# A change to a kernel

A Trainium2 kernel in raw Bass. Each change is traced through the code before it is run; then its result is given, and at the end why.

## The inputs

The reference program's inputs, by name, type and shape:

~~~text
x: float32 [4, 512, 256]
ctx_1024: float32 [4, 1024, 256]
L0_attn_Wq: float32 [256, 256]
L0_attn_bq: float32 [256]
L0_attn_Wk: float32 [256, 256]
L0_attn_bk: float32 [256]
L0_attn_Wv: float32 [256, 2048]
L0_attn_bv: float32 [2048]
L0_attn_gamma: float32 [256]
L0_attn_beta: float32 [256]
L0_xattn_Wq: float32 [256, 1024]
L0_xattn_Wk: float32 [256, 1024]
L0_xattn_Wv: float32 [256, 1024]
L0_xattn_Wo: float32 [1024, 256]
L0_ffn_router_w: float32 [8, 256]
L0_ffn_w1_w: float32 [8, 1024, 256]
L0_ffn_w1_b: float32 [8, 1024]
L0_ffn_w2_w: float32 [8, 256, 1024]
L0_ffn_w2_b: float32 [8, 256]
L0_ffn_wg_w: float32 [8, 1024, 256]
L0_ffn_wg_b: float32 [8, 1024]
L1_attn_W_qkv: float32 [256, 768]
L1_attn_qn_w: float32 [256]
L1_attn_kn_w: float32 [256]
L1_attn_W_out: float32 [256, 256]
L1_attn_b_out: float32 [256]
L1_xattn_Wv: float32 [16, 16]
L1_xattn_Wk: float32 [16, 16]
L1_xattn_Wq: float32 [16, 16]
L1_xattn_Wo: float32 [256, 256]
L1_xattn_bo: float32 [256]
L1_ffn_gate_w: float32 [16, 256]
L1_ffn_w_gate: float32 [16, 256, 128]
L1_ffn_w_up: float32 [16, 256, 128]
L1_ffn_w_down: float32 [16, 128, 256]
L1_ffn_sw_gate: float32 [256, 128]
L1_ffn_sw_up: float32 [256, 128]
L1_ffn_sw_down: float32 [128, 256]
~~~

## The kernel

This version passes the check below. Parts that the changes do not touch are left out, as marked.

~~~python
from contextlib import ExitStack
import numpy as np
import concourse.bass as bass
from concourse import mybir
F32 = mybir.dt.float32
F32R = mybir.dt.float32r
BF16 = mybir.dt.bfloat16
I32 = mybir.dt.int32
ALU = mybir.AluOpType
ACT = mybir.ActivationFunctionType
AX = mybir.AxisListType
P = 128
NT = 16
NB = 4
D = 256
S = 512
SX = 1024
# ... lines 18 to 20 left out
NBLK = (2 * NT * P + 8 * (BLK - 1)) // BLK
# ... lines 22 to 25 left out
    def wait_ge(self, sem, n):
        if n > self.met.get(sem.name, 0):
            self.met[sem.name] = n
            self.e.wait_ge(sem, n)
class Turns:
    def __init__(self, banks):
        self.banks, self.order, self.at = banks, [], {}
# ... lines 33 to 35 left out
    def bank(self, *use):
        return self.banks[self.at[use] % len(self.banks)]
# ... lines 38 to 40 left out
def program(nc, a, out):
    with ExitStack() as ctx:
        def sem(name):
            return ctx.enter_context(nc.semaphore(name))
# ... lines 45 to 47 left out
        def stage_sems(c, k, tag, names, skip=0):
            first = kept + k % 2 * set_n + skip
            assert skip + len(names.split()) <= set_n
            return {n: c.enter_context(nc.semaphore(f"{tag}_{n}", first + i)) for i, n in enumerate(names.split())}
# ... lines 52 to 59 left out
        def sbuf(c, name, shape, dt=F32):
            return c.enter_context(nc.sbuf_tensor(name, shape, dt))
# ... lines 62 to 65 left out
        PS = ctx.enter_context(nc.psum_tensor("PS", [P, 8, 512], F32))
        one_bank = [PS[:, i, :] for i in range(8)]
        x = sbuf(ctx, "x", [P, NT, D])
        xT = sbuf(ctx, "xT", [P, 2, NT * P])
# ... lines 70 to 91 left out
        def dve_norm(dve, j, b, dst=None):
# ... lines 93 to 98 left out
        def pe_turn(pe, j, b, h, bank, src=None):
# ... lines 100 to 107 left out
        def act_turn(act, j, b, h, bank, cols=None):
# ... lines 109 to 112 left out
            for k in range(2):
                if cols is None:
                    act.e.activation(o[:, k], v[:, k], ACT.Copy).then_inc(ln["xt"], 1)
                else:
                    act.e.activation(o[:, k], v[:, k], ACT.Identity, bias=cols[:, 1, k:k + 1],
                                     scale=cols[:, 0, k:k + 1]).then_inc(ln["xt"], 1)
        def attention(c, stage, tag, n, nh, nk, dvp, chunks, scale, group, n_out, zero, at, own):
# ... lines 120 to 122 left out
            T = nh * kt_n
# ... lines 124 to 126 left out
            KS = [sbuf(c, f"{tag}KS{i}", [P, len(chunks), nh, nk], F32R) for i in range(NBUF)]
            QS = [sbuf(c, f"{tag}QS{i}", [P, len(chunks), nh, S], F32R) for i in range(NBUF)]
            V = [sbuf(c, f"{tag}V{i}", [P, kt_n, nh // 2, 6 if wide_v else 5, dvp], F32R) for i in range(NBUF)]
# ... lines 130 to 134 left out
            Mx = [sbuf(c, f"{tag}Mx{i}", [P, nh, 4, halves]) for i in range(2)]
            Mq = [sbuf(c, f"{tag}Mq{i}", [P, 4, nh]) for i in range(2)]
            NMt = sbuf(c, f"{tag}NM", [32 + nh, S], F32R)
            NM = [NMt[0:nh, :], NMt[32:32 + nh, :]]
            stk, row = ([s[f"{w}{i}"] for i in range(k)] for w, k in (("stk", 3), ("row", 2)))
            n_stk, n_max = own["n_stk"], nh * 4 * halves
            ring = Turns(one_bank[0:3])
# ... lines 142 to 169 left out
            def pe_prog(pe):
                own["begin"]("pe", pe)
                for u, t in windows():
                    gt = u * T + t
                    if 0 <= u < n:
# ... lines 175 to 180 left out
                        for ci, (r0, r1) in enumerate(chunks):
                            rows = r1 if ci < last else 97
# ... lines 183 to 185 left out
                    for lag, src, low in ((LH, Ph, False), (LL, Pl, True)):
# ... lines 187 to 191 left out
                        ob = one_bank[6 + gh % 2]
# ... lines 193 to 213 left out
                    for name, v, i in side(u, t):
                        if name == "max":
                            h, qt, half = i // (4 * halves), i // halves % 4, i % halves
# ... lines 217 to 231 left out
            def act_prog(act):
                own["begin"]("act", act)
                for u, t in windows():
                    gt = u * T + t
                    if 0 <= u < n:
# ... lines 237 to 240 left out
                        bias = own["bias"](act, u, kt)
# ... lines 242 to 249 left out
                    if 0 <= gv < n * T and gv % kt_n == kt_n - 1:
                        v, h = gv // T, gv % T // kt_n
                        gh = v * nh + h
                        ob, rows = one_bank[6 + gh % 2], slice(dvp * h, dvp * h + dvp)
# ... lines 254 to 262 left out
            def dve_prog(dve):
                own["begin"]("dve", dve)
                dve.wait_ge(g["ident"], 16)
                for u, t in windows():
                    gt = u * T + t
# ... lines 268 to 274 left out
                    if not wide_v and 0 <= gv < n * T and gv % kt_n == kt_n - 1:
                        v, h = gv // T, gv % T // kt_n
                        gh, low, rows = v * nh + h, (0, 64)[h % 2], slice(32 * h, 32 * h + 32)
# ... lines 278 to 280 left out
                    for name, v, i in side(u, t):
                        if name == "max":
                            h, qt, half = i // (4 * halves), i // halves % 4, i % halves
# ... lines 284 to 287 left out
                                dve.e.tensor_reduce(o, bank, AX.X, ALU.max).then_inc(s["red"], 1)
# ... lines 289 to 302 left out
                            dve.e.tensor_scalar(NM[v % 2], ring.bank("turn", v, 0)[0:nh, :], -1.0, None,
                                                ALU.mult).then_inc(s["nm"], 1)
# ... lines 305 to 311 left out
                            dve.e.tensor_tensor(o, o, rr, ALU.mult).then_inc(s["rec"], 1)
                        else:
                            own["dve"](dve, k, name, v, i)
            def pool_prog(pool):
# ... lines 316 to 326 left out
                for u, t in windows():
                    gt = u * T + t
# ... lines 329 to 349 left out
        def l0_attention(c, w_x, cT_x):
# ... lines 351 to 356 left out
            wv = sbuf(c, "a_wv", [P, 2, 8 * D])
            bvb = sbuf(c, "a_bvb", [P, 8 * D])
            zt = sbuf(c, "zt", [P, NBLK * BLK * D // P // 16])
            ck = [sbuf(c, f"a_ck{i}", [P, S], F32R) for i in range(2)]
            cq = [sbuf(c, f"a_cq{i}", [P, S], F32R) for i in range(2)]
# ... lines 362 to 395 left out
            def pe(pe, k, name, u, i):
# ... lines 397 to 415 left out
                elif name == "ot" and hg:
                    half, g2 = i % 2, i // 2
# ... lines 418 to 426 left out
            def act(act, k, name, u, i):
                s, b, hg = k["s"], u // 2, u % 2
                if name in ("k", "q"):
                    dst, col, j = (ck, 3, 2 * u) if name == "k" else (cq, 2, 2 * u + 1)
# ... lines 431 to 433 left out
                    act.e.activation(dst[0][:], k["ring"].bank(name, u, i), ACT.Identity,
                                     bias=cols[:, col, hg:hg + 1]).then_inc(s["hi"], 1)
# ... lines 436 to 446 left out
            def dve(dve, k, name, u, i):
                s, b, hg = k["s"], u // 2, u % 2
                if name in ("klo", "qlo"):
                    dst, col, j = (ck, 3, 2 * u) if name == "klo" else (cq, 2, 2 * u + 1)
# ... lines 451 to 453 left out
                    dve.e.scalar_tensor_tensor(dst[1][:], k["ring"].bank(name[0], u, 0), cols[:, col, hg:hg + 1],
                                               dst[0][:].bitcast(F32), ALU.add, ALU.subtract).then_inc(s["lo"], 1)
# ... lines 456 to 458 left out
                    dve.e.tensor_tensor(vf[:], k["ring"].bank("v", u, 0).rearrange("p (t n) -> p t n", t=4),
                                        bvs[:, hg * P:(hg + 1) * P].unsqueeze(1).broadcast_to([P, 4, P]),
                                        ALU.add).then_inc(w["vb"], 1)
# ... lines 462 to 466 left out
                        dve.e.tensor_tensor(k["V"][u % 3][:, :, gg, 0:5:4, :], v[:, gg],
                                            k["V"][u % 3][:, :, gg, 1:4:2, :].bitcast(F32), ALU.subtract).then_inc(s["vlo"], 1)
                elif name == "ot" and hg:
                    half, g2 = i % 2, i // 2
# ... lines 471 to 476 left out
                        dve.e.tensor_tensor(xv, vw[:, :, gi, :], xv, ALU.add).then_inc(s["res"], 1)
# ... lines 478 to 505 left out
            def sp(sp, k, name, u, i):
                if name in ("klo", "qlo"):
                    s, src = k["s"], ck if name == "klo" else cq
                    dst, order = (k["KS"], (0, 0, 1)) if name == "klo" else (k["QS"], (0, 1, 0))
# ... lines 510 to 519 left out
            def put(t, *items):
                at.setdefault(t, []).extend(items)
# ... lines 522 to 540 left out
            once = {}
# ... lines 542 to 546 left out
            return attention(c, 0, "a", 8, 4, S, 32, [(0, 96)], 32 ** -0.5, 2, 2, False, at, dict(
                n_stk=24, n_vhi=2, n_zf=0, uses=uses, released=released, begin=begin, once=once, mask=None,
                bias=lambda act, u, kt: 0.0, pe=pe, act=act, dve=dve, pool=pool, sp=sp))
        def l0_cross(c, cT, w):
            wo = sbuf(c, "x_wo", [P, 8, D])
            ck = [sbuf(c, f"x_ck{i}", [P, SX], F32R) for i in range(2)]
            cq = [sbuf(c, f"x_cq{i}", [P, S], F32R) for i in range(2)]
            ind = sbuf(c, "x_ind", [P, 512], BF16)
            counts = sbuf(c, "x_sums", [P, 2, 8])
            ones = sbuf(c, "x_ones", [P, P], BF16)
# ... lines 557 to 643 left out
            def dve(dve, k, name, u, i):
# ... lines 645 to 649 left out
                elif name == "cnt" and hp == 0:
# ... lines 651 to 654 left out
                    dve.e.tensor_scalar(mb[b % 2][:, i * 512:(i + 1) * 512], k["ring"].bank("mb", u, i), 0.5, NEG,
                                        ALU.is_lt, ALU.mult).then_inc(xw["mb"], 1)
                    dve.e.tensor_copy(counts[:, :, i * 4:i * 4 + 4],
                                      k["ring"].bank("kb", u, i)[:, 0:8].rearrange("p (k q) -> p k q", k=2)).then_inc(xw["cnt"], 1)
                    if i == 1:
                        kv = kb[b % 2]
                        dve.wait_ge(xw["cnt"], 2 * b + 2)
                        dve.wait_ge(s["exp"], (u - 8) * k["T"])
                        dve.e.tensor_tensor(kv[:], counts[:, 0, :], counts[:, 1, :], ALU.add).then_inc(xw["kb"], 1)
                        dve.wait_ge(xw["kb"], 2 * b + 1)
                        dve.e.tensor_scalar(kv[:], kv[:], 0.5, NEG, ALU.is_lt, ALU.mult).then_inc(xw["kb"], 1)
                elif name in ("klo", "qlo"):
                    j = 3 * u + (i if name == "klo" else 2)
                    dve.wait_ge(s["hi"], j + 1)
                    if u > 0:
                        dve.wait_ge(k["stk"][(u - 1) % 3], 16 * 12 * ((u - 1) // 3 + 1))
                    r = slice(i * 512, i * 512 + 512)
                    hi, lo = (ck[0][:, r], ck[1][:, r]) if name == "klo" else (cq[0][:], cq[1][:])
                    dve.e.tensor_tensor(lo, k["ring"].bank(name[0], u, i), hi.bitcast(F32), ALU.subtract).then_inc(s["lo"], 1)
                elif name == "vlo":
                    dve.wait_ge(s["vhi"], 2 * u + i + 1)
                    dve.wait_ge(s["vl"], (u - 2) * k["T"])
                    v = k["ring"].bank("v", u, i).rearrange("p (q s c) -> p q s c", q=4, s=2)
                    vt = k["V"][u % 3][:, i * 4:i * 4 + 4, 0, :, :]
                    dve.e.tensor_tensor(vt[:, :, 3:6:2, :], v, vt[:, :, 0:3:2, :].bitcast(F32), ALU.subtract).then_inc(s["vlo"], 1)
                elif name == "wo" and hp % 2:
                    xv = x[:, 4 * b + i, :]
                    dve.wait_ge(s["ob"], 4 * (u // 2) + i + 1)
                    dve.e.tensor_tensor(xv, k["ring"].bank("wo", u, i)[:, 0:D], xv, ALU.add).then_inc(s["res"], 1)
                elif name == "st" and hp == 7:
                    dve.wait_ge(s["res"], 16 * (b + 1))
# ... lines 686 to 688 left out
            def mask(dve, s, u, i, half, bank, o):
                b = u // 8
                dve.wait_ge(xw["mb"], 2 * b + 2)
                dve.wait_ge(s["red"], 16 * u + i - 1)
                return dve.e.tensor_tensor_reduce(junk[i % 2][:], bank, mb[b % 2][:, half * 512:half * 512 + 512],
                                                  1.0, -3e38, ALU.add, ALU.max, o)
            def bias(act, u, kt):
# ... lines 696 to 700 left out
            def sp(sp, k, name, u, i):
                s = k["s"]
                if (name, i) in (("klo", 1), ("qlo", 0)):
                    key = name == "klo"
                    src, dst, order = (ck, k["KS"], (0, 0, 1)) if key else (cq, k["QS"], (0, 1, 0))
                    sp.wait_ge(s["lo"], 3 * u + (2 if key else 3))
                    sp.wait_ge(s["score"], (u - 2) * k["T"])
                    for h in range(2):
                        for (d, ch), j in zip(((0, 0), (64, 0), (0, 1)), order):
                            sp.e.dma_start(dst[u % 3][d:d + 64, ch, h, :].bitcast(F32),
                                           src[j][64 * h:64 * h + 64, :].bitcast(F32)).then_inc(k["stk"][u % 3], 16)
                elif (name, i) == ("vlo", 1):
                    sp.wait_ge(s["vm"], 2 * u + 2)
                    if u + 1 < k["n"]:
                        sp.e.dma_start(w[:], a["x_w"][(u + 1) % 8]).then_inc(xw["w"], 16)
                    if u % 8 == 7 and u // 8 + 1 < NB:
                        sp.e.dma_start(cT[:], a["ctxT"][u // 8 + 1]).then_inc(xw["c"], 16)
            at = {}
            def put(t, *items):
                at.setdefault(t, []).extend(items)
# ... lines 721 to 733 left out
            put(8, ("qlo", 2, 0))
# ... lines 735 to 738 left out
            for j in range(4):
                put(5 + j, ("rec", -1, j))
                put(7 + j, ("wo", -1, j))
            put(15, ("st", -1, 0))
            put(2, ("nr", -2, 0))
            put(14, ("tp", -2, 0))
            put(15, ("tp", -2, 1))
            return attention(c, 1, "x", 32, 2, SX, 64, [(0, 128), (0, 64)], 0.125, 2, 1, True, at, dict(
# ... lines 747 to 763 stand in the diff
            OT = [sbuf(c, f"y_OT{i}", [P, 4, S]) for i in range(2)]
            Mx = [sbuf(c, f"y_Mx{i}", [P, 4, 4, 2]) for i in range(2)]
            Mq = [sbuf(c, f"y_Mq{i}", [P, 4, 4]) for i in range(2)]
            NMt = sbuf(c, "y_NM", [36, S], F32R)
            NM = [NMt[0:4, :], NMt[32:36, :]]
            ring = Turns(one_bank[5:8])
            ob = one_bank[4]
            at = {t: [] for t in range(T)}
            for j in range(32):
                at[(j // 4 - 3) % T].append(("max", 2 if j < 12 else 1, j))
# ... lines 774 to 799 stand in the diff
            def side(u, t):
# ... lines 801 to 807 stand in the diff
                        o.append((name, v, i))
                return o
            for u, t in windows():
                for name, v, i in side(u, t):
                    if name in ("max", "turn", "k", "q", "v", "wo"):
                        ring.add(name, v, i)
                    elif name == "tp":
                        ring.add("tp", 20 + v // 4, i)
            def take(pe, *use):
                prev = ring.before(*use)
                if prev is not None:
                    name, v, i = prev
                    if name == "max":
                        pe.wait_ge(s["red"], 32 * v + i + 1)
# ... lines 822 to 828 stand in the diff
                        pe.wait_ge(s["res"], 4 * (v // 4) + i + 1)
                    elif name == "tp":
# ... lines 831 to 839 stand in the diff
            def values(pe, gv):
                if not 0 <= gv < n * T:
                    return
                v, kt = gv // T, gv % T
                if kt == 0:
                    pe.wait_ge(s["ev"], v)
                    pe.wait_ge(s["vc"], 2 * (v // 2) + 2)
                    pe.wait_ge(s["one"], 2)
                for h in range(4):
                    pe.wait_ge(s["exp"], 2 * gv + h // 2 + 1)
# ... lines 850 to 872 stand in the diff
                        values(pe, gt - 1)
# ... lines 874 to 885 stand in the diff
                            pe.wait_ge(s["mq"], v + 1)
                            for qt in range(4):
                                m = pe.e.transpose(bank[0:4, qt * P:(qt + 1) * P], Mq[v % 2][:, qt, :], ident[:])
# ... lines 889 to 903 stand in the diff
                                                start=True, stop=True)
                            m.then_inc(s["vm"], 1)
                        elif name == "wo":
                            bank = take(pe, "wo", v, j)
                            pe.wait_ge(s["mul"], v + 1)
                            for kk in range(4):
                                m = pe.e.matmul(bank[:, 0:D], OT[b % 2][:, kk, j * P:(j + 1) * P], wo[:, kk, :],
                                                start=kk == 0, stop=kk == 3)
                            m.then_inc(s["ob"], 1)
                        elif name == "tp":
                            pe_turn(pe, 20 + b, b, j, take(pe, "tp", 20 + b, j))
                        if at_i == halfway[0]:
                            values(pe, gt - 1)
            def act_prog(act):
                begin(act)
                for u, t in windows():
# ... lines 920 to 943 stand in the diff
                            act.wait_ge(s[f"den{v % 2}"], 16 * (v // 2))
                            act.e.activation(E[v % 2][:], ob, ACT.Copy).then_inc(s["ev"], 1)
                        elif name == "tp":
                            act_turn(act, 20 + v // 4, v // 4, j, ring.bank("tp", 20 + v // 4, j))
            def dve_prog(dve):
# ... lines 949 to 977 stand in the diff
                        elif name == "res":
                            xv = x[:, 4 * b + j, :]
                            dve.wait_ge(s["xb"], b + 1)
                            dve.wait_ge(s["ob"], 4 * b + j + 1)
                            dve.e.tensor_tensor(xv, ring.bank("wo", v, j)[:, 0:D], xv, ALU.add).then_inc(s["res"], 1)
                        elif name == "st":
                            dve.wait_ge(s["res"], 4 * (b + 1))
                            dve_stats(dve, 20 + b, b)
                        elif name == "nr":
                            dve_norm(dve, 20 + b, b)
            def pool_prog(pool):
# ... lines 989 to 998 stand in the diff
                            b = v // 4
# ... lines 1000 to 1005 stand in the diff
                            pool.wait_ge(s["ob"], 4 * (v // 4 - 1))
                            pool.e.tensor_tensor(OT[v // 4 % 2][:, v % 4, :], E[v % 2][:], R[v % 2][:], ALU.mult).then_inc(s["mul"], 1)
                        elif name == "st":
                            pool_rstd(pool, 20 + v // 4)
            def sp_prog(sp):
# ... lines 1011 to 1031 stand in the diff
                            sp.wait_ge(s[f"dc{v % 2}"], 16 * (v // 2))
                            sp.e.dma_start(yd[v % 2], E[v % 2][16:P:32, :]).then_inc(s[f"den{v % 2}"], 16)
                            sp.wait_ge(s[f"den{v % 2}"], 16 * (v // 2 + 1))
                            sp.wait_ge(s[f"dr{v % 2}"], 16 * (v // 2))
                            sp.e.dma_start(C[v % 2][:], yd[v % 2].rearrange("h (a n) -> (h a) n", n=16)).then_inc(s[f"dc{v % 2}"], 16)
                        elif name == "rec":
                            sp.wait_ge(s["rec"], v + 1)
                            sp.wait_ge(s[f"rb{v % 2}"], 16 * 4 * (v // 2))
                            sp.e.dma_start(yr[v % 2].rearrange("h (a n) -> (h a) n", n=16), C[v % 2][:]).then_inc(s[f"dr{v % 2}"], 16)
                            sp.wait_ge(s[f"dr{v % 2}"], 16 * (v // 2 + 1))
# ... lines 1042 to 1050 stand in the diff
            for t in range(NT):
                for k in range(2):
                    m = pe.e.matmul(bank[:, t * ne:(t + 1) * ne], xT[:, k, t * P:(t + 1) * P], w[:, k, :],
                                    start=k == 0, stop=k == 1)
            m.then_inc(done, 1)
        def l0_experts(c, wl, wy, posi, gab):
# ... lines 1057 to 1073 left out
            red = sbuf(c, "m_red", [P, 3, NT])
            M = sbuf(c, "m_M", [P, NT, 8])
# ... lines 1076 to 1084 left out
            thr, earlier, turn = cst[:, 0:8], cst[:, 8:72].rearrange("p (e f) -> p e f", e=8), cst[:, 72:72 + NBLK]
# ... lines 1086 to 1103 left out
            def pe_turned(pe, j):
                pe_take(pe, a_block(j))
                pe.wait_ge(m[f"xb{j % 3}"], 16 * (j // 3 + 1))
# ... lines 1107 to 1165 left out
            def act_prog(act):
# ... lines 1167 to 1169 left out
                act.e.activation(p8, p8, ACT.Exp).then_inc(m["pe"], 1)
                act.e.dma_start(wl["w"][:], a["l_w"]).then_inc(lw["w"], 16)
                act.e.dma_start(wl["wo"][:], a["l_wo"]).then_inc(lw["w"], 16)
                act.e.dma_start(wl["bd"][:], a["l_bd"]).then_inc(lw["w"], 16)
# ... lines 1174 to 1179 stand in the diff
                    act.wait_ge(m["gtp"], q + 1)
                    act.e.activation(gT[:, 4 * q:4 * q + 4, :], A[a_bias(q, 0) % 2][0:8, :].rearrange("p (t n) -> p t n", t=4),
                                     ACT.Copy).then_inc(m["gT"], 1)
                def yb(j):
                    for i in range(2):
# ... lines 1185 to 1187 left out
                        act.e.activation(YB[j % 2][:, i, :], V2[n % 2][:, 0:D], ACT.Copy).then_inc(m["y"], 1)
                for j in range(NBLK):
                    act.wait_ge(m[f"fb{j % 3}"], 16 * (j // 3 + 1))
                    for f in range(8):
# ... lines 1192 to 1194 left out
                        act.e.activation(G[n % 3][:], T2[n % 2][:, 0, 0:BLK], ACT.Gelu, bias=FB[j % 3][:, 0, f:f + 1]).then_inc(m["g"], 1)
# ... lines 1196 to 1198 left out
            def dve_prog(dve):
# ... lines 1200 to 1209 left out
                v.tensor_tensor(p8, lg, wide(red[:, 0, :], 8), ALU.subtract).then_inc(m["lg"], 1)
# ... lines 1211 to 1224 left out
                v.tensor_tensor(gates[:], M[:], p8, ALU.mult).then_inc(m["gate"], 1)
                src = M
                for r, sh in enumerate((1, 2, 4, 8)):
                    o = Mc[r % 2]
                    v.tensor_copy(o[:, 0:sh, :], src[:, 0:sh, :]).then_inc(m["scan"], 1)
                    v.tensor_tensor(o[:, sh:, :], src[:, sh:, :], src[:, 0:NT - sh, :], ALU.add).then_inc(m["scan"], 1)
                    dve.wait_ge(m["scan"], 2 * r + 2)
                    src = o
                v.tensor_tensor(low[:], src[:], M[:], ALU.subtract).then_inc(m["scan"], 1)
# ... lines 1234 to 1330 left out
        def l1_linear(c, wl, posi, gab):
            wqkv, wout, qkw, bo, bd = (wl[n] for n in ("w", "wo", "qkw", "bo", "bd"))
# ... lines 1333 to 1339 left out
            rec = sbuf(c, "l_rec", [P, 2, 2, 8])
# ... lines 1341 to 1375 left out
            order = [(0, False), (1, False), (2, False), (0, True), (3, False), (1, True), (2, True), (3, True)]
# ... lines 1377 to 1551 left out
                        dve.e.tensor_tensor(x[:, t, :], x[:, t, :], bo[:], ALU.add).then_inc(l["xb"], 1)
# ... lines 1553 to 1587 left out
        def l1_experts(c):
# ... lines 1589 to 1686 left out
            def dve_prog(dve):
# ... lines 1688 to 1706 left out
                v.tensor_tensor(sc[:], A[1][:, 0:NT * NE].rearrange("p (t e) -> p t e", e=NE),
                                xr[:].unsqueeze(2).broadcast_to([P, NT, NE]), ALU.mult).then_inc(s["lg"], 1)
# ... lines 1709 to 1725 left out
                def down(n):
                    e_, nb = steps[n]
                    for i in range(2):
                        dve.wait_ge(s["down"], 2 * n + i + 1)
                        for j in range(2):
                            t = 4 * nb + 2 * i + j
                            src = V2[(2 * n + i) % 2][:, j * D:(j + 1) * D]
                            dve.wait_ge(s["acc"], 16 * e_ - 15 + t)
                            if e_ < NE:
                                v.scalar_tensor_tensor(x[:, t, :], src, comb[:, t, e_:e_ + 1], x[:, t, :],
                                                       ALU.mult, ALU.add).then_inc(s["acc"], 1)
                            else:
                                v.tensor_tensor(x[:, t, :], src, x[:, t, :], ALU.add).then_inc(s["acc"], 1)
                dve.wait_ge(s["xsq"], NT)
                for n in range(len(steps)):
                    dve.wait_ge(s["g"], n + 1)
                    dve.wait_ge(s["down"], 2 * (n - 2))
                    v.tensor_tensor(H[n % 3][:], T2[n % 2][:, 1, :], G[n % 2][:], ALU.mult).then_inc(s["h"], 1)
# ... lines 1744 to 1750 left out
            def pool_prog(pool):
                begin(pool)
                def split_expert(e_):
                    pool.wait_ge(s["wh"], e_ + 1)
                    pool.wait_ge(s["up"], 4 * (e_ - 1))
                    pool.e.tensor_tensor(WP[e_ % 2][1][:], WG[e_ % 3][:], WP[e_ % 2][0][:].bitcast(F32),
                                         ALU.subtract).then_inc(s["wl"], 1)
                split_expert(0)
                pool.wait_ge(g["half"], 1)
# ... lines 1760 to 1767 left out
            def sp_prog(sp):
# ... lines 1769 to 1778 left out
                sp.wait_ge(s["o"], 16 * NB)
            return pe_prog, act_prog, dve_prog, pool_prog, sp_prog
        xw = sems("xp", "w c wo ones ind cm mb cnt kb")
        yw = sems("yp", "w c0 c1 bo xb")
# ... lines 1783 to 1785 left out
        with ExitStack() as c1:
            cT_x = sbuf(c1, "x_cT0", [P, 2, SX])
            w_x = sbuf(c1, "x_w", [P, 2, 3, P])
            with ExitStack() as c0:
                stages.append(l0_attention(c0, w_x, cT_x))
# ... lines 1791 to 1797 stand in the diff
                                                             ("bo", [P, D]), ("bd", [P, P + 8]))}
                m = stage_sems(c2, 2, "m", "rw cst rt lg pe chain M gate scan pm own pos posi gtp gT b2m b2x xtp xt up g h down y "
                                           "xb0 xb1 xb2 fb0 fb1 fb2 w0 w1 w2 v0 v1 v2 ys0 ys1")
                posi = sbuf(c2, "m_posi", [P, NT, 2], I32)
                gab = sbuf(c2, "m_gab", [P, 2, NT])
                with ExitStack() as c0:
                    stages.append(l0_experts(c0, wl, wy, posi, gab))
                with ExitStack() as c0:
                    stages.append(l1_linear(c0, wl, posi, gab))
            with ExitStack() as c0:
                stages.append(l1_cross(c0, wy))
# ... lines 1809 to 1836 left out
def layouts(i):
# ... lines 1838 to 1846 left out
    inter = lambda w: w.reshape(D, 64, 16).transpose(0, 2, 1).reshape(2, P, 8, P).transpose(2, 1, 0, 3)
    o["x_w"] = np.stack([wq, inter(f("L0_xattn_Wk")), inter(f("L0_xattn_Wv"))], 3)
    o["x_wo"] = kt(f("L0_xattn_Wo"))
    o["m_rw"] = kt(f("L0_ffn_router_w").T)
    up = lambda w: w.transpose(0, 2, 1).reshape(8, 2, P, 1024).transpose(0, 2, 1, 3)
    o["m_w1"] = np.stack([up(f("L0_ffn_wg_w")), up(f("L0_ffn_w1_w"))], 3)
    o["m_w2"] = f("L0_ffn_w2_w").transpose(0, 2, 1).reshape(8, 8, P, D).transpose(0, 2, 1, 3)
    o["m_fb"] = np.stack([f("L0_ffn_wg_b").reshape(8, 8, P), f("L0_ffn_w1_b").reshape(8, 8, P)], 1).transpose(0, 3, 1, 2)
    o["m_cst"] = np.concatenate([np.arange(8) * BLK, np.tril(np.ones((8, 8)), -1).ravel(), np.arange(NBLK)]).astype(np.float32)
    o["m_tri"] = np.stack([np.triu(np.ones((P, P), np.float32), 1), np.ones((P, P), np.float32)], 1)
    o["m_b2"] = f("L0_ffn_w2_b")
    o["l_w"], o["l_wo"] = kt(f("L1_attn_W_qkv")), kt(f("L1_attn_W_out"))
    o["l_qkw"] = np.concatenate([f("L1_attn_qn_w"), f("L1_attn_kn_w")])
# ... lines 1860 to 1872 stand in the diff
    o["y_bo"] = f("L1_xattn_bo")
    o["n_gw"] = f("L1_ffn_gate_w")
    ex = lambda w, s: np.concatenate([f(w), f(s)[None]], 0).reshape(17, 2, P, P).transpose(0, 2, 1, 3)
    o["n_w1"] = np.stack([ex("L1_ffn_w_gate", "L1_ffn_sw_gate"), ex("L1_ffn_w_up", "L1_ffn_sw_up")], 3)
    o["n_w2"] = np.concatenate([f("L1_ffn_w_down"), f("L1_ffn_sw_down")[None]], 0)
    return {k: np.ascontiguousarray(v) for k, v in o.items()}
# ... lines 1879 to 1890 left out
~~~

## The check

Each version is built for the chip and then run in the instruction-level simulator with its race detector on. The run must end, and the outputs must be finite and agree with the reference within bounds. A version can fail by a data race, a semaphore race, a deadlock, NaN or inf, wrong values, a read of memory that it has not written, or a refusal by the build. The simulator fills memory that was never written with NaN and refuses most reads of bytes that still belong to an earlier tile.

## Change 1, to the kernel above

~~~diff
--- before.py
+++ after.py
@@ -747,17 +747,16 @@
                 n_stk=12, n_vhi=2, n_zf=9, uses=uses, released=released, begin=begin, once={}, mask=mask, bias=bias,
                 pe=pe, act=act, dve=dve, pool=pool, sp=sp))
         def l1_cross(c, wy):
-            wo, bo, wqk, wv = wy["wo"], wy["bo"], wy["wqk"], wy["wv"]
+            wo, bo, wqk, wv, kone = wy["wo"], wy["bo"], wy["wqk"], wy["wv"], wy["kone"]
             cT = [wy["c0"], wy["c1"]]
-            n, T, NB3, scale = 16, 8, 3, 1.0 / 16
-            s = stage_sems(c, 4, "y", "proj hi lo vm vc one max red mq turn nm score exp pv ev rec mul ob res xb "
-                                      "stk0 stk1 stk2 row0 row1 den0 den1 dc0 dc1 dr0 dr1 rb0 rb1")
-            KS = [sbuf(c, f"y_KS{i}", [P, 4, SX], F32R) for i in range(NB3)]
-            QS = [sbuf(c, f"y_QS{i}", [P, 4, S], F32R) for i in range(NB3)]
+            n, T, NBK, scale = 16, 8, 3, 1.0 / 16
+            s = stage_sems(c, 4, "y", "proj hi cf lo vm vc one max red mq turn nm score exp pv ev rec mul ob res xb "
+                                      "row0 row1 den0 den1 dc0 dc1 dr0 dr1 rb0 rb1")
+            K = [[sbuf(c, f"y_K{i}{j}", [P, SX], F32R) for j in range(2)] for i in range(NBK)]
+            Q = [[sbuf(c, f"y_Q{i}{j}", [P, S], F32R) for j in range(2)] for i in range(NBK)]
+            F = [sbuf(c, f"y_F{i}", [P, S]) for i in range(3)]
             V = [sbuf(c, f"y_V{i}", [P, 8, 8, 32]) for i in range(2)]
             Pt = [sbuf(c, f"y_P{i}", [P, 2, S]) for i in range(4)]
-            ck = [sbuf(c, f"y_ck{i}", [P, SX], F32R) for i in range(2)]
-            cq = [sbuf(c, f"y_cq{i}", [P, S], F32R) for i in range(2)]
             E = [sbuf(c, f"y_E{i}", [P, S]) for i in range(2)]
             C = [sbuf(c, f"y_C{i}", [P, 16]) for i in range(2)]
             R = [sbuf(c, f"y_R{i}", [P, S]) for i in range(2)]
@@ -774,26 +773,22 @@
             def put(t, i, *item):
                 at[t].insert(i, item)
             put(5, 0, "mq", 1, 0)
-            put(5, 1, "turn", 1, 0)
-            put(5, 4, "nm", 1, 0)
-            put(6, 0, "k", 3, 0)
-            put(6, 3, "klo", 3, 0)
-            put(7, 0, "k", 3, 1)
-            put(7, 3, "klo", 3, 1)
+            put(5, 3, "turn", 1, 0)
             put(0, 0, "ev", -1, 0)
-            put(0, 1, "q", 2, 0)
-            put(0, 4, "qlo", 2, 0)
-            put(1, 0, "v", 2, 0)
-            put(2, 0, "v", 2, 1)
+            put(1, 0, "k", 2, 0)
+            put(2, 0, "k", 2, 1)
+            put(3, 0, "q", 2, 0)
+            put(6, 0, "v", 3, 0)
+            put(7, 0, "v", 3, 1)
             put(3, 0, "rec", -1, 0)
             put(5, 0, "mul", -1, 0)
             for j in range(4):
                 put(6 + j // 2, 3 * (j % 2), "wo", -1, j)
-                put(6 + j // 2, 3 * (j % 2) + 2, "res", -1, j)
+                put(6 + j // 2, 3 * (j % 2) + 3, "res", -1, j)
             put(0, 8, "st", -2, 0)
             put(1, 8, "nr", -2, 0)
             put(2, 0, "tp", -2, 0)
-            put(3, 0, "tp", -2, 1)
+            put(4, 0, "tp", -2, 1)
             put(0, 0, "xb", 0, 0)
             def windows():
                 return [(u, t) for u in range(-3, n + 2) for t in range(T)]
@@ -801,7 +796,7 @@
                 o = []
                 for name, du, i in at[t]:
                     v = u + du
-                    once = name in ("k", "klo", "q", "qlo", "v") and v % 2
+                    once = name == "v" and v % 2
                     last = name in ("wo", "res", "st", "nr", "tp") and v % 4 != 3
                     first = name == "xb" and v % 4
                     if 0 <= v < n and not (once or last or first):
@@ -822,7 +817,7 @@
                     elif name == "turn":
                         pe.wait_ge(s["nm"], v + 1)
                     elif name in ("k", "q"):
-                        pe.wait_ge(s["lo"], 3 * (v // 2) + (i + 1 if name == "k" else 3))
+                        pe.wait_ge(s["cf"], 3 * v + (i + 1 if name == "k" else 3))
                     elif name == "v":
                         pe.wait_ge(s["vc"], 2 * (v // 2) + i + 1)
                     elif name == "wo":
@@ -831,9 +826,7 @@
                         pe.wait_ge(ln["xt"], 4 * v + 2 * i + 2)
                 return ring.bank(*use)
             def max_of(j):
-                return j // 16, j // 4 % 4, j // 2 % 2, j % 2
-            def stacked(u):
-                return s[f"stk{u // 2 % NB3}"], 16 * 48 * (u // 2 // NB3 + 1)
+                return j // 8, j // 4 % 2, j % 4
             def begin(e, clears=False):
                 enter(e, 4, clears)
                 e.wait_ge(ln["xt"], 4 * 20)
@@ -850,23 +843,26 @@
                     m = pe.e.matmul(ob[32 * h:32 * h + 32, :], V[v // 2 % 2][:, kt, v % 2 * 4 + h, :],
                                     Pt[(2 * gv + h // 2) % 4][:, h % 2, :], start=kt == 0, stop=kt == T - 1)
                 m.then_inc(s["pv"], 1)
+            def scores(pe, gt):
+                u, t = gt // T, gt % T
+                if not 0 <= u < n:
+                    return
+                Ku, Qu = K[u % NBK], Q[u % NBK]
+                if t == 0:
+                    pe.wait_ge(s["lo"], 3 * (u + 1))
+                    pe.wait_ge(s[f"row{u % 2}"], 16 * 4 * (u // 2 + 1))
+                for pp in range(2):
+                    pe.wait_ge(s["exp"], 2 * gt + pp - 1)
+                for i, (k, q, rows) in enumerate(((0, 0, 17), (0, 1, 16), (1, 0, 16))):
+                    for h in range(4):
+                        r = slice(32 * h, 32 * h + rows)
+                        m = pe.e.matmul(one_bank[h], Ku[k][r, t * P:(t + 1) * P], Qu[q][r, :], start=i == 0, stop=i == 2)
+                m.then_inc(s["score"], 1)
             def pe_prog(pe):
                 begin(pe)
                 for u, t in windows():
                     gt = u * T + t
-                    if 0 <= u < n:
-                        i, g0 = u // 2 % NB3, u % 2 * 2
-                        if t == 0:
-                            pe.wait_ge(*stacked(u))
-                            pe.wait_ge(s[f"row{u % 2}"], 16 * 4 * (u // 2 + 1))
-                            pe.wait_ge(g["kone"], 16 * 12)
-                        for pp in range(2):
-                            pe.wait_ge(s["exp"], 2 * gt + pp - 1)
-                            for h in range(2):
-                                r = slice(64 * h, 64 * h + 49)
-                                m = pe.e.matmul(one_bank[2 * pp + h], KS[i][r, g0 + pp, t * P:(t + 1) * P],
-                                                QS[i][r, g0 + pp, :], start=True, stop=True)
-                            m.then_inc(s["score"], 1)
+                    scores(pe, gt)
                     todo = side(u, t)
                     halfway = [i for i, w in enumerate(todo) if w[0] == "max"][1:2] or [len(todo) - 1]
                     if not todo:
@@ -874,12 +870,11 @@
                     for at_i, (name, v, j) in enumerate(todo):
                         b, hf = v // 4, v // 2 % 2
                         if name == "max":
-                            pp, qt, half, h = max_of(j)
-                            i, r = v // 2 % NB3, slice(64 * h, 64 * h + 48)
+                            qt, half, h = max_of(j)
+                            r = slice(32 * h, 32 * h + 16)
                             bank = take(pe, "max", v, j)
-                            pe.wait_ge(*stacked(v))
-                            pe.e.matmul(bank, QS[i][r, v % 2 * 2 + pp, qt * P:(qt + 1) * P],
-                                        KS[i][r, v % 2 * 2 + pp, half * 512:(half + 1) * 512],
+                            pe.wait_ge(s["hi"], 3 * (v + 1))
+                            pe.e.matmul(bank, Q[v % NBK][0][r, qt * P:(qt + 1) * P], K[v % NBK][0][r, half * 512:(half + 1) * 512],
                                         start=True, stop=True).then_inc(s["max"], 1)
                         elif name == "turn":
                             bank = take(pe, "turn", v, j)
@@ -889,15 +884,17 @@
                             m.then_inc(s["turn"], 1)
                         elif name == "k":
                             bank = take(pe, "k", v, j)
-                            pe.wait_ge(yw["w"], 48)
+                            pe.wait_ge(yw["w"], 64)
                             pe.wait_ge(yw[f"c{hf}"], 16 * (b + 1))
-                            pe.e.matmul(bank, wqk[:, 1, :], cT[hf][:, j * 512:(j + 1) * 512],
+                            pe.e.matmul(bank, wqk[:, 1, v % 2, :], cT[hf][:, j * 512:(j + 1) * 512],
                                         start=True, stop=True).then_inc(s["proj"], 1)
                         elif name == "q":
                             bank = take(pe, "q", v, j)
-                            pe.e.matmul(bank, wqk[:, 0, :], xT[:, hf, b * S:(b + 1) * S], start=True, stop=True).then_inc(s["proj"], 1)
+                            pe.e.matmul(bank, wqk[:, 0, v % 2, :], xT[:, hf, b * S:(b + 1) * S], start=True, stop=True).then_inc(s["proj"], 1)
                         elif name == "v":
                             bank = take(pe, "v", v, j)
+                            pe.wait_ge(yw["w"], 64)
+                            pe.wait_ge(yw[f"c{hf}"], 16 * (b + 1))
                             for q in range(4):
                                 kt = 4 * j + q
                                 m = pe.e.matmul(bank[:, q * P:(q + 1) * P], cT[hf][:, kt * P:(kt + 1) * P], wv[:],
@@ -920,24 +917,30 @@
                     gt = u * T + t
                     if 0 <= u < n:
                         act.wait_ge(s["pv"], gt - 1)
+                        act.wait_ge(s["score"], gt + 1)
                         for pp in range(2):
-                            act.wait_ge(s["score"], 2 * gt + pp + 1)
                             act.e.activation(Pt[(2 * gt + pp) % 4][:], PS[:, 2 * pp:2 * pp + 2, :], ACT.Exp,
                                              scale=scale).then_inc(s["exp"], 1)
                     for name, v, j in side(u, t):
-                        U = v // 2
                         if name in ("k", "q"):
-                            act.wait_ge(s["proj"], 3 * U + (j + 1 if name == "k" else 3))
-                            if U > 0:
-                                act.wait_ge(*stacked(v - 2))
-                            o = ck[0][:, j * 512:(j + 1) * 512] if name == "k" else cq[0][:]
-                            act.e.activation(o, ring.bank(name, v, j), ACT.Copy).then_inc(s["hi"], 1)
+                            p = 3 * v + (j if name == "k" else 2)
+                            r = slice(j * 512, j * 512 + 512)
+                            act.wait_ge(s["proj"], p + 1)
+                            act.wait_ge(s["score"], T * (v - NBK + 1))
+                            o, bias = (K[v % NBK][0][:, r], kone[:, 0:1]) if name == "k" else (Q[v % NBK][0][:], 0.0)
+                            act.e.activation(o, ring.bank(name, v, j), ACT.Identity, bias=bias).then_inc(s["hi"], 1)
+                            act.wait_ge(s["lo"], p - 2)
+                            act.e.activation(F[p % 3][:], ring.bank(name, v, j), ACT.Copy).then_inc(s["cf"], 1)
                         elif name == "v":
-                            act.wait_ge(s["vm"], 2 * U + j + 1)
-                            act.wait_ge(s["pv"], 2 * T * (U - 1))
-                            act.e.activation(V[U % 2][:, 4 * j:4 * j + 4, :, 0:16],
+                            act.wait_ge(s["vm"], 2 * (v // 2) + j + 1)
+                            act.wait_ge(s["pv"], 2 * T * (v // 2 - 1))
+                            act.e.activation(V[v // 2 % 2][:, 4 * j:4 * j + 4, :, 0:16],
                                              ring.bank("v", v, j).rearrange("p (t h c) -> p t h c", t=4, h=8),
                                              ACT.Copy).then_inc(s["vc"], 1)
+                        elif name == "turn":
+                            act.wait_ge(s["turn"], v + 1)
+                            act.wait_ge(s[f"row{v % 2}"], 16 * 4 * (v // 2))
+                            act.e.activation(NM[v % 2], ring.bank("turn", v, 0)[0:4, :], ACT.Copy, scale=-1.0).then_inc(s["nm"], 1)
                         elif name == "ev":
                             act.wait_ge(s["pv"], T * (v + 1))
                             act.wait_ge(s["mul"], v - 1)
@@ -949,29 +952,17 @@
                 begin(dve)
                 for u, t in windows():
                     for name, v, j in side(u, t):
-                        U, b = v // 2, v // 4
+                        b = v // 4
                         if name == "max":
-                            pp, qt, half, h = max_of(j)
+                            qt, half, h = max_of(j)
                             dve.wait_ge(s["max"], 32 * v + j + 1)
-                            dve.e.tensor_reduce(Mx[v % 2][:, 2 * pp + h, qt, half:half + 1], ring.bank("max", v, j), AX.X,
+                            dve.e.tensor_reduce(Mx[v % 2][:, h, qt, half:half + 1], ring.bank("max", v, j), AX.X,
                                                 ALU.max).then_inc(s["red"], 1)
                         elif name == "mq":
                             dve.wait_ge(s["red"], 32 * (v + 1))
                             dve.wait_ge(s["turn"], v - 1)
                             dve.e.tensor_reduce(Mq[v % 2][:].rearrange("p q h -> p h q"), Mx[v % 2][:], AX.X,
                                                 ALU.max).then_inc(s["mq"], 1)
-                        elif name == "nm":
-                            dve.wait_ge(s["turn"], v + 1)
-                            dve.wait_ge(s[f"row{v % 2}"], 16 * 4 * (v // 2))
-                            dve.e.tensor_scalar(NM[v % 2], ring.bank("turn", v, 0)[0:4, :], -1.0, None,
-                                                ALU.mult).then_inc(s["nm"], 1)
-                        elif name in ("klo", "qlo"):
-                            dve.wait_ge(s["hi"], 3 * U + (j + 1 if name == "klo" else 3))
-                            if U > 0:
-                                dve.wait_ge(*stacked(v - 2))
-                            r = slice(j * 512, j * 512 + 512)
-                            hi, lo = (ck[0][:, r], ck[1][:, r]) if name == "klo" else (cq[0][:], cq[1][:])
-                            dve.e.tensor_tensor(lo, ring.bank(name[0], v, j), hi.bitcast(F32), ALU.subtract).then_inc(s["lo"], 1)
                         elif name == "rec":
                             dve.wait_ge(s[f"dc{v % 2}"], 16 * (v // 2 + 1))
                             dve.e.reciprocal(C[v % 2][:], C[v % 2][:]).then_inc(s["rec"], 1)
@@ -989,10 +980,6 @@
                 begin(pool)
                 for i in range(2):
                     pool.e.memset(V[i][:, :, :, 16:32], 1.0).then_inc(s["one"], 1)
-                for i in range(NB3):
-                    for h in range(2):
-                        pool.e.dma_start(KS[i][64 * h + 48:64 * h + 49, :, :],
-                                         a["ones"].rearrange("o (h n) -> o h n", h=4)).then_inc(g["kone"], 16)
                 for u, t in windows():
                     for name, v, j in side(u, t):
                         if name == "xb":
@@ -1000,6 +987,14 @@
                             pool.wait_ge(yw["bo"], 16)
                             xv = x[:, 4 * b:4 * b + 4, :]
                             pool.e.tensor_tensor(xv, xv, bo[:].unsqueeze(1).broadcast_to([P, 4, D]), ALU.add).then_inc(s["xb"], 1)
+                        elif name in ("k", "q"):
+                            p = 3 * v + (j if name == "k" else 2)
+                            r = slice(j * 512, j * 512 + 512)
+                            w = K[v % NBK] if name == "k" else Q[v % NBK]
+                            pool.wait_ge(s["hi"], p + 1)
+                            pool.wait_ge(s["cf"], p + 1)
+                            pool.wait_ge(s["score"], T * (v - NBK + 1))
+                            pool.e.tensor_tensor(w[1][:, r], F[p % 3][:], w[0][:, r].bitcast(F32), ALU.subtract).then_inc(s["lo"], 1)
                         elif name == "mul":
                             pool.wait_ge(s[f"rb{v % 2}"], 16 * 4 * (v // 2 + 1))
                             pool.wait_ge(s["ev"], v + 1)
@@ -1011,21 +1006,11 @@
                 begin(sp, True)
                 for u, t in windows():
                     for name, v, j in side(u, t):
-                        U = v // 2
-                        if (name, j) in (("klo", 1), ("qlo", 0)):
-                            key = name == "klo"
-                            src, dst, order = (ck, KS, (0, 0, 1)) if key else (cq, QS, (0, 1, 0))
-                            sp.wait_ge(s["lo"], 3 * U + (2 if key else 3))
-                            sp.wait_ge(s["score"], 4 * T * (U - NB3 + 1))
-                            for h in range(8):
-                                for d, k in enumerate(order):
-                                    p0 = 64 * (h % 2) + 16 * d
-                                    sp.e.dma_start(dst[U % NB3][p0:p0 + 16, h // 2, :].bitcast(F32),
-                                                   src[k][16 * h:16 * h + 16, :].bitcast(F32)).then_inc(s[f"stk{U % NB3}"], 16)
-                        elif name == "nm":
+                        if name == "turn":
                             sp.wait_ge(s["nm"], v + 1)
+                            sp.wait_ge(s["lo"], 3 * (v + 1))
                             for h in range(4):
-                                sp.e.dma_start(QS[U % NB3][64 * (h % 2) + 48:64 * (h % 2) + 49, v % 2 * 2 + h // 2, :].bitcast(F32),
+                                sp.e.dma_start(Q[v % NBK][0][32 * h + 16:32 * h + 17, :].bitcast(F32),
                                                NM[v % 2][h:h + 1, :].bitcast(F32)).then_inc(s[f"row{v % 2}"], 16)
                         elif name == "ev":
                             sp.wait_ge(s["ev"], v + 1)
@@ -1042,9 +1027,10 @@
                             sp.wait_ge(s["mul"], v - 1)
                             for h in range(4):
                                 sp.e.dma_start(R[v % 2][32 * h:32 * h + 32, :], yr[v % 2][h].partition_broadcast(32)).then_inc(s[f"rb{v % 2}"], 16)
-                        elif (name, j) == ("v", 1) and v // 4 + 1 < NB:
+                        elif name == "k" and j == 1 and v % 4 in (1, 3) and v // 4 + 1 < NB:
                             hf = v // 2 % 2
-                            sp.wait_ge(s["vm"], 2 * U + 2)
+                            sp.wait_ge(s["vm"], 2 * (v // 2) + 2)
+                            sp.wait_ge(s["proj"], 3 * v + 2)
                             sp.e.dma_start(cT[hf][:], a["ctxT"][v // 4 + 1][:, hf, :]).then_inc(yw[f"c{hf}"], 16)
             return pe_prog, act_prog, dve_prog, pool_prog, sp_prog
         def pe_router(pe, bank, w, ne, done):
@@ -1174,6 +1160,7 @@
                 act.e.dma_start(wy["wo"][:], a["y_wo"]).then_inc(yw["w"], 16)
                 act.e.dma_start(wy["wqk"][:], a["y_wqk"]).then_inc(yw["w"], 16)
                 act.e.dma_start(wy["wv"][:], a["y_wv"]).then_inc(yw["w"], 16)
+                act.e.dma_start(wy["kone"][:], a["y_kone"]).then_inc(yw["w"], 16)
                 for hf in range(2):
                     act.e.dma_start(wy[f"c{hf}"][:], a["ctxT"][0][:, hf, :]).then_inc(yw[f"c{hf}"], 16)
                 for q in range(4):
@@ -1791,7 +1778,7 @@
             with ExitStack() as c0:
                 stages.append(l0_cross(c0, cT_x, w_x))
         with ExitStack() as c1:
-            wy = {n: sbuf(c1, f"y_{n}", sh) for n, sh in (("wo", [P, 4, D]), ("bo", [P, D]), ("wqk", [P, 2, P]), ("wv", [P, P]),
+            wy = {n: sbuf(c1, f"y_{n}", sh) for n, sh in (("wo", [P, 4, D]), ("bo", [P, D]), ("wqk", [P, 2, 2, P]), ("wv", [P, P]), ("kone", [P, 1]),
                                                          ("c0", [P, SX]), ("c1", [P, SX]))}
             with ExitStack() as c2:
                 wl = {n: sbuf(c2, f"l_{n}", sh) for n, sh in (("w", [P, 2, 768]), ("wo", [P, 2, D]), ("qkw", [P, 512]),
@@ -1860,13 +1847,15 @@
     o["l_bo"] = f("L1_attn_b_out")
     eye8 = np.kron(np.eye(8, dtype=np.float32), np.ones((16, 1), np.float32))
     o["l_bd"] = np.concatenate([np.repeat(eye8, 16, 1), eye8], 1)
-    blk = np.zeros((3, 8, 16, 8, 16), np.float32)
+    blk = np.zeros((8, 16, 2, 8, 32), np.float32)
+    wv = np.zeros((8, 16, 8, 16), np.float32)
     for h in range(8):
-        blk[0, h, :, h, :] = f("L1_xattn_Wq").T
-        blk[1, h, :, h, :] = f("L1_xattn_Wk").T
-        blk[2, h, :, h, :] = f("L1_xattn_Wv").T
-    o["y_wqk"] = blk[0:2].reshape(2, P, P).transpose(1, 0, 2)
-    o["y_wv"] = blk[2].reshape(P, P)
+        blk[h, :, 0, h, 0:16] = f("L1_xattn_Wq").T
+        blk[h, :, 1, h, 0:16] = f("L1_xattn_Wk").T
+        wv[h, :, h, :] = f("L1_xattn_Wv").T
+    o["y_wqk"] = blk.reshape(P, 2, 2, P)
+    o["y_wv"] = wv.reshape(P, P)
+    o["y_kone"] = (np.arange(P) % 32 == 16).astype(np.float32).reshape(P, 1)
     wo = np.zeros((16, 32, D), np.float32)
     wo[:, 0:16, :] = f("L1_xattn_Wo").T.reshape(16, 16, D)
     o["y_wo"] = kt(wo.reshape(512, D))
~~~

### Trace

1. The diff in order, without judgement.
 - Header of `l1_cross`: `KS`, `QS`, `ck`, `cq` become pairs `K[i][j]`, `Q[i][j]`, three `F` tiles are added, `stk0..2` go and `cf` comes.
 - Schedule: `k`/`q` run per unit `v`, the `v` projection moves to `put(6, 0, "v", 3, 0)` and `put(7, 0, "v", 3, 1)`, `nm` folds into `turn`, `klo`/`qlo` vanish, and `res` and `tp` shift.
 - `take`: `k`/`q` banks are released by `cf`.
 - PE: new `scores`, 12 matmuls into banks 0 to 3 with one `score` increment; `max` uses 16 rows; `wqk` has a `v % 2` index.
 - ACT: writes `K`/`Q` high parts, `F`, and `NM`; the `vc` wait is rewritten with `v // 2`.
 - DVE loses `nm`, `klo`, `qlo`. Pool loses the ones DMAs and gains the low subtraction. SP loses stacking and moves the `cT` reload.
 - A fourth `yw["w"]` load for `kone`, and new layouts.

2. Layout. `blk` is (8,16,2,8,32), reshaped to [128, 2, 2, 128]. `wqk[:, 1, v % 2, :]` therefore holds four heads at columns 32h to 32h+15, with zeros above. The projected bank has key h at partitions 32h..32h+15 and zero at 32h+16. `bias=kone[:, 0:1]` puts 1 at row 32h+16 of `K[..][0]`. `Q[..][0]` row 32h+16 receives `NM` by DMA. The rows (17, 16, 16) give hi·hi plus the max row, hi·lo and lo·hi. Row 16 of `K[..][1]` becomes 0-1, but only 16 rows of it are read. The arithmetic closes.

3. Does the coarser maximum spoil values? It uses only high parts, but the same shift enters numerator and denominator of each query, so it cancels after normalisation.

4. PSUM and row tiles. Head h starts at partition 32h and writes `one_bank[h]`, so row tiles do not share a bank in `scores`; the Trainium skill's PSUM page makes that a collision only when they do. Each bank has one group, opened by i=0 and closed by i=2. The loop on `pp` leaves `exp` ≥ 2gt before any matmul, which is both exps of gt-1. That closes the reuse of banks 0 to 3.

5. `K`/`Q`/`F` handshakes. p = 3v+j; `proj`, `hi`, `cf`, `lo` each rise once per p. At p=3, `F[0]` is rewritten after `lo` ≥ 1, meaning p=0 was subtracted. `K[v % 3]` is rewritten after `score` ≥ 8(v-2), so unit v-3 is finished. For v=3 that is 8, available before window 1, t=1. PE reuses the bank after `cf`, which ACT issues after its `hi` read. SP writes row 16 of `Q` after `lo` ≥ 3(v+1), so Pool's read of it is done, and `max` does not read that row. Closed.

6. `kone` and the first projections. `yw["w"]` now has four loads, 64, and both `k` and `v` wait on 64; ACT reads `kone` only after a `proj` increment that follows that wait. The semaphore list has 31 names against 33 earlier. The lines that declare DRAM inputs are left out, so nothing is concluded about `y_kone` there.

7. `cT` reload. For b=0, hf=0 it is issued at `k`, v=1, j=1, after `vm` ≥ 2 and `proj` ≥ 5, the last readers of `c0`. The next reader is `v`, v=4, which waits `c0` ≥ 32. Closed.

8. The moved `v` projection. Only even v survives `once = name == "v" and v % 2`. The item sits at t=6 and 7 with offset 3, so it runs in window u = v-3. Earlier it sat at t=1 and 2 with offset 2, in window v-2. ACT does:
 `act.wait_ge(s["pv"], 2 * T * (v // 2 - 1))`
 before writing `V[v // 2 % 2]`. Is the awaited count reachable at the new place?
 - v=0, window -3: the target is -16, no wait.
 - v=2, window -1: the target is 0, no wait.
 - v=4, window 1, t=6: the target is 2·8·1 = 16.

9. Following v=4. `pv` rises once per `values` call, so 16 means gv = 0..15, that is all of units 0 and 1. The call with gv=15 waits `pe.wait_ge(s["exp"], 2 * gv + h // 2 + 1)`, that is 31 and 32. ACT's order at window (1, 6), gt=14, is first the two exps, bringing `exp` to 30, then `for name, v, j in side(u, t)`, where the `v` item stops it. The exps 31 and 32 belong to gt=15, at window (1, 7), later on the same ACT stream.

10. Can something else supply `pv` 16 or exps 31 and 32? `pv` is incremented only in `values`, and `exp` only at the top of ACT's window. PE can go at most to gv=14, giving `pv` = 15. Then `values(15)` needs `exp` 31. ACT waits for `pv` 16, PE waits for ACT. The queue is in order, and the `wait_ge` helper emits the instruction since 16 exceeds anything ACT has met: its `s["pv"]` wait at gt=14 was only 13.

11. Checking against the old placement: v=4 ran in window 2, t=1, after ACT's exps for gt=17, and PE issues `values(15)` during gt=16. The same target of 16 was then reachable. So the move by seven windows earlier breaks it. A middle trip, v=8, would be window 5, t=6, target 48 = units 0..5, with the current unit 5 having gt=46 and 47 outstanding: same shape. The last, v=14, window 11, target 96, likewise.

12. Could PE be held earlier and change the failure? The `v`, 4, 0 bank is released by `vc` ≥ 5, which ACT never gives; a later `take` of that bank may stall PE before `values(14)`. That is the same cycle.

13. Other places. `turn` on ACT waits `turn` ≥ v+1 and the `row` count for `NM` reuse; `take` still waits `nm`. Pool's `tensor_tensor` has SBUF operands only, which its engine permits. `K`, `Q` and `F` take far less than the old `KS`, `QS`; the `wqk` growth is about half a KiB.

14. Forecast. Steps 2 to 7 and 13 show no race, bad operand or wrong value before the last stage's window 1. The cycle of steps 9 and 10 holds on every schedule: ACT's wait for `pv` 16 precedes the exps which `pv` 16 needs. The expected first failure is a deadlock in `l1_cross`.

Verdict before the run: it deadlocks (chance of passing: 3 in 100).

### Result

The version deadlocked.

~~~text
DeadlockException: Deadlock detected!
simulate(): machine quiescent with 32 timeline(s) still parked — deadlock:
  core 0 I-10849: parked on SemWait { wait: SyncWait { sync_type: semaphore, id: 159, ant_name: Some("y_vc"), wait_mode: sem_ge_imm, wait_value: Some(5), wait_reg: None }, receive_overhead_ns: 29 }
  core 0 I-20538: parked on SemWait { wait: SyncWait { sync_type: semaphore, id: 168, ant_name: Some("y_pv"), wait_mode: sem_ge_imm, wait_value: Some(16), wait_reg: None }, receive_overhead_ns: 8 }
[cut]
~~~

## Trying a fix

Steps 8 to 12 found this. The parked `y_pv` wait for 16 is ACT's write of `V[0]` for v=4; the `y_vc` wait for 5 is `take` on its bank. The message is cut. A third `V` buffer keeps the earlier projection, with matching modulo, reuse and `one` counts.

~~~diff
--- before.py
+++ after.py
@@ -756,5 +756,5 @@
             Q = [[sbuf(c, f"y_Q{i}{j}", [P, S], F32R) for j in range(2)] for i in range(NBK)]
             F = [sbuf(c, f"y_F{i}", [P, S]) for i in range(3)]
-            V = [sbuf(c, f"y_V{i}", [P, 8, 8, 32]) for i in range(2)]
+            V = [sbuf(c, f"y_V{i}", [P, 8, 8, 32]) for i in range(3)]
             Pt = [sbuf(c, f"y_P{i}", [P, 2, S]) for i in range(4)]
             E = [sbuf(c, f"y_E{i}", [P, S]) for i in range(2)]
@@ -838,8 +838,8 @@
                     pe.wait_ge(s["ev"], v)
                     pe.wait_ge(s["vc"], 2 * (v // 2) + 2)
-                    pe.wait_ge(s["one"], 2)
+                    pe.wait_ge(s["one"], 3)
                 for h in range(4):
                     pe.wait_ge(s["exp"], 2 * gv + h // 2 + 1)
-                    m = pe.e.matmul(ob[32 * h:32 * h + 32, :], V[v // 2 % 2][:, kt, v % 2 * 4 + h, :],
+                    m = pe.e.matmul(ob[32 * h:32 * h + 32, :], V[v // 2 % 3][:, kt, v % 2 * 4 + h, :],
                                     Pt[(2 * gv + h // 2) % 4][:, h % 2, :], start=kt == 0, stop=kt == T - 1)
                 m.then_inc(s["pv"], 1)
@@ -934,6 +934,6 @@
                         elif name == "v":
                             act.wait_ge(s["vm"], 2 * (v // 2) + j + 1)
-                            act.wait_ge(s["pv"], 2 * T * (v // 2 - 1))
-                            act.e.activation(V[v // 2 % 2][:, 4 * j:4 * j + 4, :, 0:16],
+                            act.wait_ge(s["pv"], 2 * T * (v // 2 - 2))
+                            act.e.activation(V[v // 2 % 3][:, 4 * j:4 * j + 4, :, 0:16],
                                              ring.bank("v", v, j).rearrange("p (t h c) -> p t h c", t=4, h=8),
                                              ACT.Copy).then_inc(s["vc"], 1)
@@ -979,5 +979,5 @@
             def pool_prog(pool):
                 begin(pool)
-                for i in range(2):
+                for i in range(3):
                     pool.e.memset(V[i][:, :, :, 16:32], 1.0).then_inc(s["one"], 1)
                 for u, t in windows():
~~~

For v=4 the target becomes 0; for v=6, in window 3, it becomes 16, which units 0 and 1 have already supplied. Each buffer is rewritten only after its last reader. The third buffer costs 8 KiB per partition, against about 42 KiB freed by the new `K`, `Q` and `F`. All three memsets are awaited. The remaining risk is a second fault in the altered item order or in left-out lines, which the deadlock hid. Chance of passing: 85 in 100.

The patched version passed the check.

The pass confirms that the third `V` buffer, with its modulo and reuse count, cures the deadlock and leaves no second fault for this check; the patched version was not run on a chip. It keeps every moved item, adds no order but the wait for the third memset, and gives up only 8 KiB per partition. No hunk was run alone, the third memset with its `one` count of 3 included. A later slot for the `v` items would be another place to mend.

## Why change 1 failed

A wait holds everything queued behind it on ACT, so a wait there must not need a count that rests on later ACT work. This comes from the code's order and the Trainium skill's queue rule (ScalarE is strict FIFO). Before the change the slot of `put(1, 0, "v", 2, 0)` let two buffers suffice: it ran v=4 at gt=17, after `values(15)` was issued in gt=16. A chip would hang too (not run).

The trace in hindsight. The forecast was right, by the real cause: steps 8 to 10 decided it, and step 12 foresaw the bank stall. Step 10's `pv` = 15 is an upper limit only; with that stall PE likely reaches 14. Step 11, "the move by seven windows earlier", is false: v=4 goes from gt=17 to gt=14 and its second half from 18 to 15, three slots each. Step 13, "the `wqk` growth is about half a KiB", is false: [P, 2, P] to [P, 2, 2, P] in fp32 is 1024 to 2048 bytes per partition, 1 KiB. The pass of the patched version settles, for this check, step 6's doubt about `y_kone`, whose declaring lines are left out. Step 1, "the `vc` wait is rewritten", misnames the lines: ACT's rewritten waits are on `vm` and `pv`, and `vc` is what that copy increments. Step 14's "last stage" is likely wrong too, since `l1_experts` is defined as a further stage (the line that appends it is left out).

To carry over. When a side item moves to an earlier slot of a software-pipelined schedule, recompute each count its in-order engine waits for, and check that no increment needed for it comes from work queued later on that same engine, ring-bank releases included.
